# A change to a kernel

A Trainium2 kernel in raw Bass. Each change is traced through the code before it is run; then its result is given, and at the end why.

## The inputs

From the reference program:

~~~python
kernel_name = 'mk_adaln_d2_jaxref_r8_429ca6'
~~~

The reference program's inputs, by name, type and shape:

~~~text
L0_attn_x: float32 [32, 256, 128]
L0_attn_w_q: float32 [128, 128]
L0_attn_w_k: float32 [128, 128]
L0_attn_w_v: float32 [128, 128]
L0_attn_g_q: float32 [8]
L0_attn_g_k: float32 [8]
L0_attn_w_o: float32 [128, 128]
L0_attn_b_o: float32 [128]
L0_attn_gamma: float32 [128]
L0_attn_beta: float32 [128]
L0_ffn_controller: float32 [128, 32, 4]
L0_ffn_f1: float32 [128, 32, 4, 32]
L0_ffn_bias: float32 [32, 4, 32]
L0_ffn_f2: float32 [32, 4, 32, 128]
L0_c: float32 [32, 128]
L0_wmod: float32 [128, 768]
L1_attn_Wq: float32 [128, 128]
L1_attn_bq: float32 [128]
L1_attn_Wk: float32 [128, 128]
L1_attn_bk: float32 [128]
L1_attn_Wv: float32 [128, 128]
L1_attn_bv: float32 [128]
L1_attn_Wo: float32 [128, 128]
L1_attn_bo: float32 [128]
L1_ffn_w1_w: float32 [512, 128]
L1_ffn_w1_s: float32 [512]
L1_ffn_w2_w: float32 [512, 128]
L1_ffn_w2_s: float32 [512]
L1_ffn_h1_w: float32 [512, 512]
L1_ffn_h1_s: float32 [512]
L1_ffn_h2_w: float32 [512, 512]
L1_ffn_h2_s: float32 [512]
L1_ffn_w3_w: float32 [128, 512]
L1_ffn_w3_s: float32 [128]
L1_c: float32 [32, 128]
L1_wmod: float32 [128, 768]
~~~

## The kernel

This version passes the check below. Parts that the changes do not touch are left out, as marked.

~~~python
from contextlib import ExitStack
import numpy as np
import concourse.bass as bass
from concourse import mybir
F32 = mybir.dt.float32
F32R = mybir.dt.float32r
F16 = mybir.dt.float16
BF16 = mybir.dt.bfloat16
I32 = mybir.dt.int32
ALU = mybir.AluOpType
ACT = mybir.ActivationFunctionType
AX = mybir.AxisListType
P = 128
B = 32
T = 256
D = 128
TT = T // P
H = 16
HD = D // H
G = 4
MOD = 6 * D
LN_EPS = 1e-5
CHUNKS = 8
# ... lines 24 to 40 left out
def wait(eng, sem, n):
    if isinstance(n, int) and n <= 0:
        return
    eng.wait_ge(sem, n)
# ... lines 45 to 47 left out
def stepped(eng, first, last, pair_first, pair_count, step):
    for b in range(first, pair_first):
        step(b, b % 2)
    with eng.Fori(0, pair_count) as i:
        step(i * 2 + pair_first, pair_first % 2)
        step(i * 2 + (pair_first + 1), (pair_first + 1) % 2)
    for b in range(pair_first + 2 * pair_count, last + 1):
        step(b, b % 2)
# ... lines 56 to 58 left out
    def sb(name, shape, dt=F32):
        return ctx.enter_context(nc.sbuf_tensor("s1_" + name, shape, dt))
    modcol, ident, wqk, bqk, small = (sbuf[k] for k in ("modcol", "ident", "wqk1", "bqk1", "small_scores"))
    squared, most, moved, step = map(sem, ("squared", "most", "moved", "step"))
# ... lines 63 to 228 left out
def attention_0(nc, ctx, dram, sbuf, psum, following):
# ... lines 230 to 234 left out
    def sb(name, shape, dt=F32):
        return ctx.enter_context(nc.sbuf_tensor("a0_" + name, shape, dt))
    X, ident, ident16 = sbuf["X"], sbuf["ident"], sbuf["ident16"]
    vpad, probs = sbuf["vpad"], sbuf["probs"]
# ... lines 239 to 261 left out
    SC = [psum[:, 1024 * i:1024 * (i + 1)] for i in range(2)]
    PO = psum[:, 2048:2048 + UNIT]
    PT, PQ = psum[:, 2560:3072], psum[:, 3072:3584]
    PV, PL = PT[:, 0:T], PT[:, T:T + 64]
    PG, PP = psum[:, 3584:3840], psum[:, 3840:4096]
    PT16 = PT.bitcast(F16)
# ... lines 268 to 272 left out
    turned, hT_done, xnT_done, qk_psum, vl_psum = map(sem, ("turned", "hT", "xnT", "qk_psum", "vl_psum"))
    squares_done, norm2_done, newton, qkn_done, logits_done = map(sem, ("squares", "norm2", "newton", "qkn", "logits"))
    gate_in_done, gate_tanh_done, gates_done, values_done = map(sem, ("gate_in", "gate_tanh", "gates", "values"))
    hi_done, lo_done, key_stacked, query_stacked, qT_done, kT_done = map(
        sem, ("hi", "lo", "key_stacked", "query_stacked", "qT", "kT"))
    kstack_psum, qstack_psum, gates_psum = map(sem, ("kstack_psum", "qstack_psum", "gates_psum"))
    scores_ready, probs_ready, heads_done = map(sem, ("scores_ready", "probs_ready", "heads_done"))
    gT_done, oT_done, wo_done, projected, x_biased, x_done = map(
        sem, ("gT", "oT", "wo_gated", "projected", "x_biased", "x_done"))
# ... lines 282 to 293 left out
        return src[:, bass.ds(b * TT, TT), :] if not isinstance(b, int) else src[:, b * TT:(b + 1) * TT, :]
    def there(b):
        return not isinstance(b, int) or 0 <= b < B
# ... lines 297 to 303 stand in the diff
        sp.dma_start(mod_norm[p][:, :, :], rows_of(n, ROW_CA0, 2)).then_inc(mod_norm_loaded, 16)
        if isinstance(n, int) and n < FIRST:
# ... lines 306 to 315 left out
    def modulate(pool, n, p):
# ... lines 317 to 373 left out
    def run():
        with nc.Block() as block:
            @block.sync
            def _(sp):
# ... lines 378 to 381 left out
                def step(b, p):
                    if there(b + 4):
                        load(sp, b + 4, p)
                    if there(b + 1):
                        load_gate(b + 1, 1 - p)
# ... lines 387 to 390 left out
                load(sp, 3, 1)
                for dst, src in dram["experts_loads"]:
# ... lines 393 to 399 stand in the diff
                    pe.wait_ge(h_done, n + 1)
                    pe.wait_ge(xn_done, n + 1)
                    wait(pe, qT_done, n - 1)
                    for i, src in enumerate((h, xn)):
                        for t in range(TT):
                            last = nc.tensor.transpose(PT[:, (i * TT + t) * P:(i * TT + t + 1) * P], src[:, t, :], ident[:, :])
                    last.then_inc(turned, 1)
                def project_qk(n):
# ... lines 408 to 412 left out
                def project_logits_v(b, p):
                    pe.wait_ge(hT_done, up_to(b + 3))
# ... lines 415 to 419 left out
                    if there(b + 1):
                        for t in range(TT):
                            last = nc.tensor.matmul(PV[:, t * D:(t + 1) * D], hT[1 - p][:, t * P:(t + 1) * P], wv[:, :], start=True, stop=True)
                    last.then_inc(vl_psum, 1)
                def turn_keys(n, p):
                    pe.wait_ge(key_stacked, n + 1)
                    pe.wait_ge(values_done, n + 1)
# ... lines 427 to 433 left out
                def turn_queries(n, p):
                    pe.wait_ge(kT_done, n + 1)
# ... lines 436 to 442 left out
                def turn_gates(n, p):
                    pe.wait_ge(gates_done, n + 1)
                    wait(pe, gT_done, n)
                    wait(pe, x_done, n - 1)
# ... lines 447 to 449 left out
                def scores(b, p, c):
                    g, r0 = c // 2, c % 2 * 2
                    if c == 0:
                        pe.wait_ge(kT_done, b + 1)
                        pe.wait_ge(qT_done, b + 1)
                    wait(pe, probs_ready, b * CHUNKS + (c - 1))
                    for kb in range(TT):
                        for r in range(2):
                            rows = slice(32 * (r0 + r), 32 * (r0 + r) + 32)
                            last = nc.tensor.matmul(SC[c % 2][:, (TT * r + kb) * T:(TT * r + kb + 1) * T],
                                                    kT[p][rows, g, kb * P:(kb + 1) * P], qT[p][rows, g, :], start=True, stop=True)
                    last.then_inc(scores_ready, 1)
                def heads(b, p, g):
                    if g == 0:
                        wait(pe, oT_done, b)
                        pe.wait_ge(values_done, b + 1)
                    pe.wait_ge(probs_ready, b * CHUNKS + (2 * g + 2))
                    for kb in range(TT):
                        for r in range(G):
                            last = nc.tensor.matmul(PO[32 * r:32 * r + 32, :], vpad[p][:, kb, G * r + g, :],
                                                    probs[:, (2 * g + r // 2) % 4, r % 2, kb, 0:UNIT],
                                                    start=(g == 0 and kb == 0), stop=(g == G - 1 and kb == TT - 1))
                    last.then_inc(heads_done, 1)
                def project_out(n, p):
                    pe.wait_ge(oT_done, n + 1)
                    pe.wait_ge(wo_done, n + 1)
                    pe.wait_ge(gT_done, up_to(n + 2))
                    wait(pe, x_done, n)
                    for t in range(TT):
                        last = nc.tensor.matmul(PP[:, t * D:(t + 1) * D], oT[:, t * P:(t + 1) * P], wo_gated[p][:, :], start=True, stop=True)
                    last.then_inc(projected, 1)
# ... lines 481 to 514 left out
            def _(act):
# ... lines 516 to 519 left out
                def gate(n, p):
# ... lines 521 to 526 left out
                    wait(act, values_done, n)
# ... lines 528 to 537 left out
                def prob(b, c):
                    act.wait_ge(scores_ready, b * CHUNKS + (c + 1))
                    wait(act, heads_done, b * G + (c // 2 - 1))
# ... lines 541 to 543 left out
                def step(b, p):
                    for c in range(CHUNKS):
                        if there(b):
                            prob(b, c)
                        if c == 0 and there(b + 1):
                            gate(b + 1, 1 - p)
                        if c == 1 and there(b + 2):
                            square(b + 2)
                        if c == 5 and there(b):
                            gT_out(b)
# ... lines 554 to 585 left out
            def _(dve):
                def turned_out(n, p):
                    dve.wait_ge(turned, n + 1)
                    wait(dve, vl_psum, n)
                    nc.vector.tensor_copy(hT[p][:, :], PT[:, 0:T]).then_inc(hT_done, 1)
                    nc.vector.tensor_scalar(xnT[:, :], PT[:, T:2 * T], gammacol[:, :], betacol[:, :], ALU.mult, ALU.add).then_inc(xnT_done, 1)
# ... lines 592 to 654 left out
                def values(n, p):
                    dve.wait_ge(vl_psum, n + 2)
                    dve.wait_ge(gates_done, n + 1)
                    wait(dve, heads_done, n * G - G)
                    nc.vector.tensor_tensor(vdiag[p], PV.rearrange("p (a r d) -> p a r d", r=G, d=HD),
                                            gate_k[:, :].rearrange("p (a r) -> p a r", r=G).unsqueeze(3).broadcast_to([P, TT * G, G, HD]),
                                            ALU.mult).then_inc(values_done, 1)
                def keys_out(n, p):
                    dve.wait_ge(kstack_psum, n + 1)
                    wait(dve, scores_ready, n * CHUNKS - CHUNKS)
                    nc.vector.tensor_copy(kT[p][:, :, :].rearrange("p g k -> p (g k)"), PT16).then_inc(kT_done, 1)
                def queries_out(n, p):
                    dve.wait_ge(qstack_psum, n + 1)
                    wait(dve, scores_ready, n * CHUNKS - CHUNKS)
                    nc.vector.tensor_copy(qT[p][:, :, :].rearrange("p g k -> p (g k)"), PT16).then_inc(qT_done, 1)
                def heads_out(n):
                    dve.wait_ge(heads_done, n * G + G)
# ... lines 672 to 675 left out
                def residual(n):
                    dve.wait_ge(projected, n + 1)
                    dve.wait_ge(x_biased, n + 1)
                    nc.vector.tensor_tensor(tiles(n), tiles(n), PP.rearrange("p (t d) -> p t d", t=TT), ALU.add).then_inc(x_done, 1)
# ... lines 680 to 761 left out
def experts_opening(nc, ctx, dram, sbuf):
    def sem(name):
        return dram["semaphores"].enter_context(nc.semaphore("e_" + name))
    def sb(name, shape, dt=F32):
        return ctx.enter_context(nc.sbuf_tensor("e_" + name, shape, dt))
# ... lines 767 to 806 left out
    def modulate(dve, n):
# ... lines 808 to 815 left out
def experts_0(nc, ctx, dram, sbuf, psum, opening, following):
    def sem(name):
        return dram["semaphores"].enter_context(nc.semaphore("e_" + name))
    def sb(name, shape, dt=F32):
        return ctx.enter_context(nc.sbuf_tensor("e_" + name, shape, dt))
# ... lines 821 to 842 left out
    bank = [psum[:, 512 * i:512 * (i + 1)] for i in range(8)]
# ... lines 844 to 853 left out
    turned_back, givenT_dve, givenT_act, out_psum, delta_done, x_done = map(
# ... lines 855 to 875 left out
    with nc.Block() as block:
# ... lines 877 to 896 left out
        def _(pe):
            def turn(i):
# ... lines 899 to 1054 left out
        def turned_out(eng, copy, done, m, q):
# ... lines 1056 to 1116 left out
        def _(pool):
            def residual(n):
                wait(pool, delta_done, n + 1)
                nc.gpsimd.tensor_tensor(tiles(n), tiles(n), delta[n % 2][:, :, :], ALU.add).then_inc(x_done, 1)
# ... lines 1121 to 1146 left out
        def _(dve):
# ... lines 1148 to 1162 left out
            def gate(m, j):
                wait(dve, gates_loaded, 16 * CB_ * (m + 1))
                n = m * CB_ + j
                wait(dve, out_psum, n + 1)
                wait(dve, x_done, n - 1)
                nc.vector.tensor_tensor(delta[n % 2][:, :, :], B_OUT.rearrange("p (t d) -> p t d", t=TT),
                                        gates[:, j:j + 1, :].broadcast_to([P, TT, D]), ALU.mult).then_inc(delta_done, 1)
# ... lines 1170 to 1232 left out
def attention_1(nc, ctx, dram, sbuf, psum, with_max, ffn_opening):
# ... lines 1234 to 1238 left out
    def sb(name, shape, dt=F32):
        if name not in sbuf["a1"]:
            sbuf["a1"][name] = ctx.enter_context(nc.sbuf_tensor("a1_" + name, shape, dt))
        return sbuf["a1"][name]
# ... lines 1243 to 1254 left out
    probs = sb("probs", [P, 4, 2, TT, T])
# ... lines 1256 to 1258 left out
    SC = [psum[:, 1024 * i:1024 * (i + 1)] for i in range(2)]
    PO = psum[:, 2048:2560]
    PT, PQ = psum[:, 2560:3072], psum[:, 3072:3584]
    PV = PT[:, T:2 * T]
    PP = psum[:, 3584:4096]
    mod_gate_loaded = [sem(f"mod_gate_loaded{i}") for i in range(2)]
    stats_done, moments_done, vareps_done, rstd_done, xhat_done = map(sem, ("stats", "moments", "vareps", "rstd", "xhat"))
    turned, hT_done, qk_psum, qk_done, v_psum, values_done = map(sem, ("turned", "hT", "qk_psum", "qk", "v_psum", "values"))
    by_cos_done, rope_products, rope_done, hi_done, stacks_done = map(sem, ("by_cos", "rope_products", "rope", "hi", "stacks"))
    stacks_psum, even_out, odd_out = map(sem, ("stacks_psum", "even_out", "odd_out"))
    scores_ready, probs_ready, heads_done = map(sem, ("scores_ready", "probs_ready", "heads_done"))
    sums_done, recip_done, heads_tok_done = map(sem, ("sums", "recip", "heads_tok"))
    oT_done, projected, delta_done, x_biased, x_done = map(
# ... lines 1272 to 1287 left out
    if with_max:
# ... lines 1289 to 1292 left out
        max_psum, rowmax_done, max_hi, max_lo, max_turned, maxT_done, sel_loaded, sel_done = map(
# ... lines 1294 to 1300 left out
        def step(b, p):
            if not is_last(b, 1):
                load_gate(b + 1, 1 - p)
# ... lines 1304 to 1309 left out
    def tensor(pe):
        def turn(n):
# ... lines 1312 to 1316 left out
        def project_qk(n, p):
# ... lines 1318 to 1322 left out
        def project_v(n, p):
            pe.wait_ge(even_out, n * 2 + 2)
            for t in range(TT):
                last = nc.tensor.matmul(PV[:, t * D:(t + 1) * D], hT[p][:, t * P:(t + 1) * P], wv[:, :], start=True, stop=True)
            last.then_inc(v_psum, 1)
# ... lines 1328 to 1360 left out
        def scores(b, p, c):
# ... lines 1362 to 1378 left out
        def heads(b, p, g):
# ... lines 1380 to 1389 left out
            last.then_inc(heads_done, 1)
        def project_out(n):
            pe.wait_ge(oT_done, n + 1)
            wait(pe, delta_done, n)
            for t in range(TT):
                last = nc.tensor.matmul(PP[:, T + t * D:T + (t + 1) * D], oT[:, t * P:(t + 1) * P], wo[:, :], start=True, stop=True)
            last.then_inc(projected, 1)
# ... lines 1397 to 1431 left out
        pe.wait_ge(x_done, B)
    def scalar(act):
# ... lines 1434 to 1438 left out
        def stacks_out(n, p, k):
            act.wait_ge(stacks_psum, n * 4 + (STACK_ORDER.index(k) + 1))
            wait(act, scores_ready, n * CHUNKS - CHUNKS)
            dst = (kT if k == 1 else qT)[p]
            nc.scalar.copy(dst[:, 2:4, :].rearrange("p g k -> p (g k)"), PQ).then_inc(odd_out, 1)
        def prob(b, c):
            act.wait_ge(scores_ready, b * CHUNKS + (c + 1))
            wait(act, heads_done, b * G + (c // 2 - 1))
            nc.scalar.activation(probs[:, c % 4, :, :, :].rearrange("p r k q -> p (r k q)"), SC[c % 2], ACT.Exp,
                                 scale=float(np.float32(1.0) / np.sqrt(np.float32(HD))) / SPLIT_SCALE ** 2).then_inc(probs_ready, 1)
        def step(b, p):
            more = not is_last(b, 1)
            for c in range(CHUNKS):
                prob(b, c)
                if c == 0 and more:
                    stacks_out(b + 1, 1 - p, 1)
                if c == 2 and more:
                    stacks_out(b + 1, 1 - p, 3)
# ... lines 1457 to 1461 left out
    def gpsimd(pool):
        def norm(n):
# ... lines 1464 to 1469 left out
        def rotate(n):
            pool.wait_ge(qk_done, n + 1)
# ... lines 1472 to 1480 left out
        def step(b, p):
            bias_x(b, p)
            if not is_last(b, 3):
                norm(b + 3)
            if not is_last(b, 2):
                rotate(b + 2)
# ... lines 1487 to 1493 left out
    def vector(dve):
        def norm_a(n):
# ... lines 1496 to 1505 left out
        def norm_b(n):
# ... lines 1507 to 1511 left out
        def turned_out(n, p):
# ... lines 1513 to 1515 left out
            nc.vector.tensor_scalar(hT[p][:, :], PT[:, 0:T], mod(0, n), mod(1, n), ALU.mult, ALU.add).then_inc(hT_done, 1)
        def add_biases(n):
# ... lines 1518 to 1520 left out
            nc.vector.tensor_tensor(qk[:, :, :, :].rearrange("p t h d -> p t (h d)"), PQ.rearrange("p (t c) -> p t c", t=TT),
                                    bqk[:, :].unsqueeze(1).broadcast_to([P, TT, 2 * D]), ALU.add).then_inc(qk_done, 1)
        def cosines(n):
            dve.wait_ge(qk_done, n + 1)
            wait(dve, rope_done, n)
            nc.vector.tensor_tensor(by_cos[:, :, :, :], qk[:, :, :, :], table(0, 0, HD), ALU.mult).then_inc(by_cos_done, 1)
        def values(n, p):
            dve.wait_ge(v_psum, n + 1)
            wait(dve, heads_done, n * G - G)
            for s in range(2):
                def heads_of(ap):
                    return ap.rearrange("p (j r d) -> p j r d", r=G, d=HD)[:, :, 2 * s:2 * s + 2, :]
                last = nc.vector.tensor_tensor(vdiag[p][s], heads_of(PV), heads_of(bv[:, :]), ALU.add)
            last.then_inc(values_done, 1)
# ... lines 1535 to 1550 left out
        def stacks_out(n, p, k):
            dve.wait_ge(stacks_psum, n * 4 + (STACK_ORDER.index(k) + 1))
            wait(dve, scores_ready, n * CHUNKS - CHUNKS)
            dst = (kT if k == 0 else qT)[p]
            nc.vector.tensor_copy(dst[:, 0:2, :].rearrange("p g k -> p (g k)"), PT).then_inc(even_out, 1)
        def sums_out(n):
            dve.wait_ge(heads_done, n * G + G)
            wait(dve, heads_tok_done, n)
            nc.vector.transpose(by_token[:, :, :, :, :].rearrange("p s k i w -> p (s k i w)"), PO).then_inc(sums_done, 1)
        def divide(n):
            dve.wait_ge(sums_done, n + 1)
            wait(dve, heads_tok_done, n)
            nc.vector.reciprocal(recip[:, :, :, :].rearrange("p s k i -> p (s k i)"),
                                 by_token[:, :, :, :, HD].rearrange("p s k i -> p (s k i)")).then_inc(recip_done, 1)
            dve.wait_ge(recip_done, n + 1)
            wait(dve, oT_done, n)
            nc.vector.tensor_tensor(heads_out_tok[:, :, :, :, :].rearrange("p k s i d -> p s k i d"), by_token[:, :, :, :, 0:HD],
                                    recip[:, :, :, :].unsqueeze(4).broadcast_to([P, 2, T // 32, 2, HD]), ALU.mult).then_inc(heads_tok_done, 1)
# ... lines 1569 to 1572 left out
        def residual(n, p):
            dve.wait_ge(projected, n + 1)
            wait(dve, x_done, n)
            dve.wait_ge(mod_gate_loaded[p], n * 8 + (16 - 8 * p))
            nc.vector.tensor_tensor(delta[:, :, :], PP[:, T:2 * T].rearrange("p (t d) -> p t d", t=TT),
                                    mod_gate[p][:, 0:1, :].broadcast_to([P, TT, D]), ALU.mult).then_inc(delta_done, 1)
            dve.wait_ge(delta_done, n + 1)
            dve.wait_ge(x_biased, n + 1)
            nc.vector.tensor_tensor(tiles(n), tiles(n), delta[:, :, :], ALU.add).then_inc(x_done, 1)
        def maxima(b):
            for c in range(CHUNKS):
                t, r0, g0 = c // G, c // 2 % 2 * 2, c % 2 * 2
                dve.wait_ge(max_psum, b * CHUNKS + (c + 1))
# ... lines 1586 to 1590 left out
            dve.wait_ge(rowmax_done, b * CHUNKS + CHUNKS)
# ... lines 1592 to 1597 left out
            wait(dve, scores_ready, b * CHUNKS)
            nc.vector.tensor_copy(maxT[:, :], SC[0][:, 0:T]).then_inc(maxT_done, 1)
        def step(b, p):
# ... lines 1601 to 1614 left out
            if not first:
                divide(b - 1)
# ... lines 1617 to 1620 left out
            if more:
                values(b + 1, 1 - p)
            if norms:
                norm_b(b + 3)
            if projects:
                split(b + 2)
            if not first:
                residual(b - 1, 1 - p)
# ... lines 1629 to 1639 left out
        if with_max:
            dve.wait_ge(sel_loaded, 16)
            nc.vector.tensor_copy(sel[:, :, :], sbuf["sel_loaded"][:, :, :]).then_inc(sel_done, 1)
        norm_a(0)
        norm_b(0)
        turned_out(0, 0)
        norm_a(1)
        norm_b(1)
# ... lines 1648 to 1650 left out
        turned_out(1, 1)
        norm_a(2)
        stacks_out(0, 0, 0)
        stacks_out(0, 0, 2)
        values(0, 0)
        add_biases(1)
        cosines(1)
        norm_b(2)
        split(1)
        stepped(dve, 0, B - 1, 1, 14, step)
        sums_out(B - 1)
        divide(B - 1)
        oT_out(B - 1)
        residual(B - 1, 1)
        ffn_opening["vector"](dve)
    return {"sync": sync, "tensor": tensor, "scalar": scalar, "gpsimd": gpsimd, "vector": vector}
def attention_1_opening(nc, ctx, dram, sbuf, psum):
    shared = ("v_psum", "values", "kstack_psum", "qstack_psum", "kT", "qT")
# ... lines 1669 to 1672 left out
    def sb(name, shape, dt=F32):
        sbuf["a1"][name] = ctx.enter_context(nc.sbuf_tensor("a1_" + name, shape, dt))
        return sbuf["a1"][name]
# ... lines 1676 to 1684 left out
    PT, PQ = psum[:, 2560:3072], psum[:, 3072:3584]
    stats_done, moments_done, vareps_done, rstd_done, xhat_done = map(sem, ("stats", "moments", "vareps", "rstd", "xhat"))
    turned, hT_done, qk_psum, qk_done, v_psum, values_done = map(sem, ("turned", "hT", "qk_psum", "qk", "v_psum", "values"))
    by_cos_done, rope_products, rope_done, hi_done, lo_done = map(sem, ("by_cos", "rope_products", "rope", "hi", "lo"))
    ones_set, key_stacked, query_stacked = map(sem, ("ones_set", "key_stacked", "query_stacked"))
    kstack_psum, qstack_psum, kT_done, qT_done = map(sem, ("kstack_psum", "qstack_psum", "kT", "qT"))
    def tile(b, t):
        return X[:, bass.ds(b * TT + t, 1), :] if not isinstance(b, int) else X[:, b * TT + t:b * TT + t + 1, :]
    def mod(j, b):
        return modcol[:, j, bass.ds(b, 1)] if not isinstance(b, int) else modcol[:, j, b:b + 1]
    def table(i, lo, hi):
# ... lines 1696 to 1703 stand in the diff
    def project_qk(pe, n, p):
        pe.wait_ge(hT_done, n + 1)
        wait(pe, kT_done, n - 1)
# ... lines 1707 to 1709 left out
    def norm(pool, n):
# ... lines 1711 to 1716 left out
    def rotate(pool, n):
        pool.wait_ge(qk_done, n + 1)
# ... lines 1719 to 1722 left out
    def norm_a(dve, n):
# ... lines 1724 to 1733 left out
    def norm_b(dve, n):
# ... lines 1735 to 1739 left out
    def turned_out(dve, n, p):
# ... lines 1741 to 1743 left out
        nc.vector.tensor_scalar(hT[p][:, :], PT[:, 0:T], mod(0, n), mod(1, n), ALU.mult, ALU.add).then_inc(hT_done, 1)
    def add_biases(dve, n):
# ... lines 1746 to 1748 left out
        nc.vector.tensor_tensor(qk[:, :, :, :].rearrange("p t h d -> p t (h d)"), PQ.rearrange("p (t c) -> p t c", t=TT),
                                bqk[:, :].unsqueeze(1).broadcast_to([P, TT, 2 * D]), ALU.add).then_inc(qk_done, 1)
    def cosines(dve, n):
        dve.wait_ge(qk_done, n + 1)
# ... lines 1753 to 1765 left out
    def high(eng, copy, n, p):
        eng.wait_ge(rope_done, n + 1)
        wait(eng, qstack_psum, n - 1)
        wait(eng, kstack_psum, n - 1)
# ... lines 1770 to 1783 left out
    return {"hT": hT, "stack": stack, "turn": turn, "project_qk": project_qk, "norm": norm, "rotate": rotate,
            "norm_a": norm_a, "norm_b": norm_b, "turned_out": turned_out, "add_biases": add_biases, "cosines": cosines,
            "rotated": rotated, "high": high, "low": low, "double_keys": double_keys, "fill_ones": fill_ones, "double_queries": double_queries}
def attention_1_bounded(nc, ctx, dram, sbuf, psum, ffn_opening, opening):
# ... lines 1788 to 1794 left out
    def sb(name, shape, dt=F32):
        if name not in sbuf["a1"]:
            sbuf["a1"][name] = ctx.enter_context(nc.sbuf_tensor("a1_" + name, shape, dt))
        return sbuf["a1"][name]
# ... lines 1799 to 1801 left out
    wo_gated = [sb(f"wo_gated{i}", [P, D]) for i in range(2)]
    hT, stack = opening["hT"], opening["stack"]
    hT.append(sb("hT1", [P, T]))
# ... lines 1805 to 1818 stand in the diff
    key_stacked, query_stacked = map(sem, ("key_stacked", "query_stacked"))
    zeroed, ones_done = map(sem, ("zeroed", "ones"))
    kstack_psum, qstack_psum, kT_done, qT_done = map(sem, ("kstack_psum", "qstack_psum", "kT", "qT"))
    scores_ready, probs_ready, heads_done = map(sem, ("scores_ready", "probs_ready", "heads_done"))
    sums_done, recip_done, heads_tok_done = map(sem, ("sums", "recip", "heads_tok"))
    oT_done, wo_done, projected, x_biased, x_done = map(
        sem, ("oT", "wo_gated", "projected", "x_biased", "x_done"))
# ... lines 1826 to 1832 left out
               else src[b:b + 1, ROW_GA1:ROW_GA1 + 2, :])
        return src.rearrange("o r d -> (o r d)").partition_broadcast(P)
# ... lines 1835 to 1841 stand in the diff
            wait(sp, wo_done, n - 1)
            sp.dma_start(mod_gate[p][:, :, :], gate_rows(n)).then_inc(mod_gate_loaded[p], 16)
        def step(b, p):
            if there(b + 1):
                load_gate(b + 1, 1 - p)
# ... lines 1847 to 1869 stand in the diff
                    src = stack[p][:, 0, t * H + G * g:t * H + G * (g + 1), :, :].rearrange("p h s d -> p (h s d)")
                    last = nc.tensor.transpose(PT16[:, g * T + t * P:g * T + (t + 1) * P], src, ident16[:, :])
            last.then_inc(qstack_psum, 1)
        def scores(b, p, c):
            g, r0 = c // 2, c % 2 * 2
            if c == 0:
                pe.wait_ge(kT_done, b + 1)
                pe.wait_ge(qT_done, b + 1)
            wait(pe, probs_ready, b * CHUNKS + (c - 1))
            for kb in range(TT):
                for r in range(2):
                    rows = slice(32 * (r0 + r), 32 * (r0 + r) + 32)
                    last = nc.tensor.matmul(SC[c % 2][:, (TT * r + kb) * T:(TT * r + kb + 1) * T],
                                            kT[p][rows, g, kb * P:(kb + 1) * P], qT[p][rows, g, :], start=True, stop=True)
            last.then_inc(scores_ready, 1)
        def heads(b, p, g):
            s = g // 2
            if g == 0:
                wait(pe, sums_done, b)
                pe.wait_ge(values_done, b + 1)
            pe.wait_ge(probs_ready, b * CHUNKS + (2 * g + 2))
# ... lines 1891 to 1897 stand in the diff
            pe.wait_ge(oT_done, n + 1)
            pe.wait_ge(wo_done, n + 1)
            wait(pe, x_done, n)
            for t in range(TT):
# ... lines 1902 to 1938 stand in the diff
            if i == 0:
                act.wait_ge(dram["ffn_loaded"], 16 * len(dram["ffn_loads"]))
            part = slice(i * WEIGHTS // PIECES, (i + 1) * WEIGHTS // PIECES)
# ... lines 1942 to 1955 stand in the diff
        every(act, step)
    def gpsimd(pool):
        def gate(n, p):
            pool.wait_ge(mod_gate_loaded[p], n * 8 + (16 - 8 * p))
            wait(pool, projected, n - 1)
            nc.gpsimd.tensor_tensor(wo_gated[p][:, :], wo[:, :], mod_gate[p][:, 0, :], ALU.mult).then_inc(wo_done, 1)
            pool.wait_ge(xhat_done, n + 1)
# ... lines 1963 to 1982 stand in the diff
            v = vpad[i]
            nc.gpsimd.memset(v[:, :, :, :], 0.0).then_inc(zeroed, 1)
# ... lines 1985 to 1990 left out
    def vector(dve):
        def values(n, p):
# ... lines 1993 to 1995 left out
            wait(dve, heads_done, n * G - G)
            for s in range(2):
                def heads_of(ap):
                    return ap.rearrange("p (j r d) -> p j r d", r=G, d=HD)[:, :, 2 * s:2 * s + 2, :]
                last = nc.vector.tensor_tensor(vdiag[p][s], heads_of(PV), heads_of(bv[:, :]), ALU.add)
            last.then_inc(values_done, 1)
        def keys_out(n, p):
            dve.wait_ge(kstack_psum, n + 1)
            wait(dve, scores_ready, n * CHUNKS - CHUNKS)
            nc.vector.tensor_copy(kT[p][:, :, :].rearrange("p g k -> p (g k)"), PQ16).then_inc(kT_done, 1)
        def queries_out(n, p):
            dve.wait_ge(qstack_psum, n + 1)
            wait(dve, scores_ready, n * CHUNKS - CHUNKS)
            nc.vector.tensor_copy(qT[p][:, :, :].rearrange("p g k -> p (g k)"), PT16).then_inc(qT_done, 1)
        def sums_out(n):
            dve.wait_ge(heads_done, n * G + G)
            wait(dve, heads_tok_done, n)
            nc.vector.transpose(by_token[:, :, :, :, :].rearrange("p s k i w -> p (s k i w)"), PO).then_inc(sums_done, 1)
        def divide(n):
            dve.wait_ge(sums_done, n + 1)
            wait(dve, heads_tok_done, n)
            nc.vector.reciprocal(recip[:, :, :, :].rearrange("p s k i -> p (s k i)"),
                                 by_token[:, :, :, :, HD].rearrange("p s k i -> p (s k i)")).then_inc(recip_done, 1)
            dve.wait_ge(recip_done, n + 1)
            wait(dve, oT_done, n)
            nc.vector.tensor_tensor(heads_out_tok[:, :, :, :, :].rearrange("p k s i d -> p s k i d"), by_token[:, :, :, :, 0:HD],
                                    recip[:, :, :, :].unsqueeze(4).broadcast_to([P, 2, T // 32, 2, HD]), ALU.mult).then_inc(heads_tok_done, 1)
# ... lines 2023 to 2026 left out
        def residual(n):
            dve.wait_ge(projected, n + 1)
            dve.wait_ge(x_biased, n + 1)
            nc.vector.tensor_tensor(tiles(n), tiles(n), PP[:, T:2 * T].rearrange("p (t d) -> p t d", t=TT), ALU.add).then_inc(x_done, 1)
        def first_step():
            opening["turned_out"](dve, 1, 1)
            opening["norm_a"](dve, 2)
            opening["add_biases"](dve, 1)
            values(0, 0)
            keys_out(0, 0)
            queries_out(0, 0)
            opening["cosines"](dve, 1)
            opening["norm_b"](dve, 2)
# ... lines 2040 to 2088 stand in the diff
FTT = FT // P
FB = FT // T
NT = B * T // FT
# ... lines 2092 to 2097 left out
def ffn_1_opening(nc, ctx, dram, sbuf, psum):
# ... lines 2099 to 2101 left out
    def sb(name, shape, dt=F32):
        sbuf["ffn"][name] = ctx.enter_context(nc.sbuf_tensor("ffn_" + name, shape, dt))
        return sbuf["ffn"][name]
# ... lines 2105 to 2123 left out
    def norm_a(dve, n):
# ... lines 2125 to 2134 left out
    def norm(pool, n):
# ... lines 2136 to 2141 left out
    def norm_b(dve, n):
# ... lines 2143 to 2147 left out
    def turn(pe, n):
# ... lines 2149 to 2153 left out
    def modulate(dve, n, split):
# ... lines 2155 to 2184 left out
def ffn_1(nc, ctx, dram, sbuf, psum, split, opening):
# ... lines 2186 to 2190 left out
    def sb(name, shape, dt=F32):
        if name not in sbuf["ffn"]:
            sbuf["ffn"][name] = ctx.enter_context(nc.sbuf_tensor("ffn_" + name, shape, dt))
        return sbuf["ffn"][name]
# ... lines 2195 to 2202 left out
    bank = [psum[:, 512 * i:512 * (i + 1)] for i in range(8)]
# ... lines 2204 to 2208 left out
    y_done, turned_back, x_done = sem("y"), sem("turned_back"), sem("x_done")
# ... lines 2210 to 2219 left out
    def make_low(eng, subtract, layer, n, k):
        eng.wait_ge(hi_done[layer], n * blocks[layer] + (k + 1))
        eng.wait_ge(full_done[layer], n * blocks[layer] + (k + 1))
        wait(eng, psum_done[layer], n * sums[layer])
# ... lines 2224 to 2227 left out
    def pair(m):
# ... lines 2229 to 2236 left out
    def sync(sp):
        def store(n):
            sp.wait_ge(x_done, n + 1)
# ... lines 2240 to 2244 left out
    def tensor(pe):
# ... lines 2246 to 2257 left out
        def turn(n):
            wait(pe, x_done, n - 3)
# ... lines 2260 to 2312 left out
    def scalar(act):
# ... lines 2314 to 2317 left out
        def gate(n, m):
            act.wait_ge(psum_done[0], n * KH + (m + 1))
            wait(act, gated_done, n * KH + (m - 1))
            nc.scalar.activation(tanh[:, m % 2, :], pair(m)[0], ACT.Tanh, scale=scales[:, 0, m:m + 1]).then_inc(tanh_done, 1)
# ... lines 2322 to 2376 left out
    def vector(dve):
# ... lines 2378 to 2380 left out
        def gate(n, m):
            dve.wait_ge(tanh_done, n * KH + (m + 1))
            wait(dve, full_done[1], n * KH + (m - 1))
            nc.vector.scalar_tensor_tensor(out=gated[:, m % 2, :], in0=tanh[:, m % 2, :], scalar=1.0, in1=pair(m)[0],
                                           op0=ALU.add, op1=ALU.mult).then_inc(gated_done, 1)
            dve.wait_ge(gated_done, n * KH + (m + 1))
            wait(dve, psum_done[1], n * KH)
            nc.vector.scalar_tensor_tensor(out=full[1][:, m, :], in0=pair(m)[1], scalar=scales[:, 1, m:m + 1],
                                           in1=gated[:, m % 2, :], op0=ALU.mult, op1=ALU.mult).then_inc(full_done[1], 1)
# ... lines 2390 to 2396 left out
        def residual(n):
            dve.wait_ge(turned_back, n + 1)
            nc.vector.tensor_tensor(tiles(n), tiles(n), bank[6].rearrange("p (t d) -> p t d", t=FTT), ALU.add).then_inc(x_done, 1)
# ... lines 2400 to 2428 left out
def adaln_program(nc, ins, out):
    with ExitStack() as ctx:
        def sb(name, shape, dt=F32):
            return ctx.enter_context(nc.sbuf_tensor(name, shape, dt))
        psum_all = ctx.enter_context(nc.psum_tensor("psum_all", [P, 8 * 512], F32))
        psum = psum_all[:, :]
        X = sb("X", [P, B * TT, D])
        sbuf = {
            "X": X, "ident": sb("ident", [P, P]), "ident16": sb("ident16", [P, P], F16),
            "modcol": sb("modcol", [P, 5, B]), "minus_half": sb("minus_half", [P, 8]),
            "eps": sb("eps", [P, 8]), "biases": sb("biases", [P, 3]),
            "small_scores": sb("small_scores", [1, 1], I32), "exact_weights": sb("exact_weights", [1, 1], I32),
        }
# ... lines 2442 to 2474 left out
        with ExitStack() as layer:
            def sbe(name, shape, dt=F32):
                return layer.enter_context(nc.sbuf_tensor(name, shape, dt))
# ... lines 2478 to 2508 left out
        with ExitStack() as layer:
            def sb2(name, shape, dt=F32):
                return layer.enter_context(nc.sbuf_tensor(name, shape, dt))
# ... lines 2512 to 2518 left out
            ffn_opening = ffn_1_opening(nc, layer, dram, sbuf, psum)
# ... lines 2520 to 2608 left out
~~~

## The check

Each version is built for the chip and then run in the instruction-level simulator with its race detector on. The run must end, and the outputs must be finite and agree with the reference within bounds. A version can fail by a data race, a semaphore race, a deadlock, NaN or inf, wrong values, a read of memory that it has not written, or a refusal by the build. The simulator fills memory that was never written with NaN and refuses most reads of bytes that still belong to an earlier tile.

## Change 1, to the kernel above

~~~diff
--- before.py
+++ after.py
@@ -297,7 +297,8 @@
     def up_to(n):
         return min(n, B) if isinstance(n, int) else n
     def every(eng, step):
-        stepped(eng, -3, B + 1, 4, 12, step)
+        for b in range(-3, B + 2):
+            step(b, b % 2)
     def load(sp, n, p):
         wait(sp, h_done, n - 1)
         wait(sp, mod_norm_loaded, n * 16)
@@ -393,7 +394,8 @@
                     sp.dma_start(dst, src).then_inc(dram["experts_loaded"], 16)
                 for n in range(HB):
                     following["load"](sp, n)
-                stepped(sp, 0, B - 1, 4, 12, step)
+                for b in range(B):
+                    step(b, b % 2)
             @block.tensor
             def _(pe):
                 def turn(n):
@@ -1696,8 +1698,7 @@
         return rope[:, i, :, lo:hi].unsqueeze(2).broadcast_to([P, TT, 2 * H, hi - lo])
     def turn(pe, n):
         pe.wait_ge(xhat_done, n + 1)
-        wait(pe, values_done, n - 1)
-        wait(pe, qT_done, n - 1)
+        wait(pe, qT_done, 1 if n == 2 else n - 2)
         for t in range(TT):
             last = nc.tensor.transpose(PT[:, t * P:(t + 1) * P], xhat[:, t, :], ident[:, :])
         last.then_inc(turned, 1)
@@ -1805,14 +1806,17 @@
     stack.append(sb("stack16_1", [P, 2, TT * H, 4, HD], F16))
     qT = [sb(f"qT16_{i}", [P, G, T], F16) for i in range(2)]
     kT = [sb(f"kT16_{i}", [P, G, T], F16) for i in range(2)]
-    probs = sb("probs", [P, 4, 2, TT, T])
+    early, late, last_two = sb("probs", [P, 4, 2, TT, T]), sb("probs_late", [P, 2, 2, TT, T]), sbuf["sel_loaded"]
+    probs = [early[:, c, :, :, :].rearrange("p r k q -> p (r k) q") for c in range(4)]
+    probs += [late[:, c, :, :, :].rearrange("p r k q -> p (r k) q") for c in range(2)]
+    probs += [last_two[:, c * H // 2:(c + 1) * H // 2, :].rearrange("p (a h) q -> p a (h q)", h=2) for c in range(2)]
     by_token, recip = sb("by_token", [P, 2, T // 32, 2, 16]), sb("recip", [P, 2, T // 32, 2])
     heads_out_tok, oT = sb("heads_tok", [P, T // 32, 2, 2, HD]), sb("oT", [P, T])
     SC = [psum[:, 1024 * i:1024 * (i + 1)] for i in range(2)]
     PO = psum[:, 2048:2560]
     PT, PQ = psum[:, 2560:3072], psum[:, 3072:3584]
-    PV = PT[:, T:2 * T]
     PP = psum[:, 3584:4096]
+    PV = PP[:, 0:T]
     PT16, PQ16 = PT.bitcast(F16), PQ.bitcast(F16)
     mod_gate_loaded = [sem(f"mod_gate_loaded{i}") for i in range(2)]
     xhat_done, hT_done, qk_done, v_psum, values_done = map(sem, ("xhat", "hT", "qk", "v_psum", "values"))
@@ -1835,7 +1839,8 @@
     def there(b):
         return not isinstance(b, int) or 0 <= b < B
     def every(eng, step):
-        stepped(eng, -1, B + 1, 4, 12, step)
+        for b in range(-1, B + 2):
+            step(b, b % 2)
     def sync(sp):
         def load_gate(n, p):
             wait(sp, x_biased, n - 1)
@@ -1847,23 +1852,25 @@
         load_gate(0, 0)
         for dst, src in dram["ffn_loads"]:
             sp.dma_start(dst, src).then_inc(dram["ffn_loaded"], 16)
-        stepped(sp, 0, B - 1, 4, 12, step)
+        for b in range(B):
+            step(b, b % 2)
     def tensor(pe):
         def project_v(n, p):
-            pe.wait_ge(hT_done, n + 2 if not (isinstance(n, int) and n + 2 > B) else B)
+            pe.wait_ge(hT_done, n + 1)
+            wait(pe, values_done, n)
             for t in range(TT):
                 last = nc.tensor.matmul(PV[:, t * D:(t + 1) * D], hT[p][:, t * P:(t + 1) * P], wv[:, :], start=True, stop=True)
             last.then_inc(v_psum, 1)
         def turn_keys(n, p):
             pe.wait_ge(key_stacked, n + 1)
-            pe.wait_ge(qk_done, n + 2 if not (isinstance(n, int) and n + 2 > B) else B)
+            pe.wait_ge(qk_done, min(n + 2, B))
             for t in range(TT):
                 for g in range(G):
                     src = stack[p][:, 1, t * H + G * g:t * H + G * (g + 1), :, :].rearrange("p h s d -> p (h s d)")
                     last = nc.tensor.transpose(PQ16[:, g * T + t * P:g * T + (t + 1) * P], src, ident16[:, :])
             last.then_inc(kstack_psum, 1)
         def turn_queries(n, p):
-            pe.wait_ge(values_done, n + 1)
+            pe.wait_ge(hT_done, min(n + 3, B) if n else 2)
             pe.wait_ge(query_stacked, n + 1)
             for t in range(TT):
                 for g in range(G):
@@ -1891,7 +1898,7 @@
             for kb in range(TT):
                 for r in range(G):
                     last = nc.tensor.matmul(PO[32 * r:32 * r + 32, s * T:(s + 1) * T], vpad[p][:, kb, G * r + g, :],
-                                            probs[:, (2 * g + r // 2) % 4, r % 2, kb, :],
+                                            probs[2 * g + r // 2][:, r % 2 * TT + kb, :],
                                             start=(g % 2 == 0 and kb == 0), stop=(g % 2 == 1 and kb == TT - 1))
             last.then_inc(heads_done, 1)
         def project_out(n, p):
@@ -1902,37 +1909,41 @@
                 last = nc.tensor.matmul(PP[:, T + t * D:T + (t + 1) * D], oT[:, t * P:(t + 1) * P], wo_gated[p][:, :], start=True, stop=True)
             last.then_inc(projected, 1)
         def step(b, p):
-            for pair in range(CHUNKS // 2):
-                if there(b):
-                    scores(b, p, 2 * pair)
-                    scores(b, p, 2 * pair + 1)
-                if pair == 0:
-                    if isinstance(b, int) and b == 0:
-                        opening["turn"](pe, 2)
-                    if there(b - 1):
-                        heads(b - 1, 1 - p, G - 1)
-                    if there(b + 2):
-                        opening["project_qk"](pe, b + 2, p)
-                    if there(b + 1):
-                        project_v(b + 1, 1 - p)
-                elif there(b):
-                    heads(b, p, pair - 1)
-                if pair == 1 and there(b + 1):
-                    turn_keys(b + 1, 1 - p)
-                if pair == 2 and there(b + 1):
-                    turn_queries(b + 1, 1 - p)
-                if pair == 3:
-                    if there(b - 1):
-                        project_out(b - 1, 1 - p)
-                    if isinstance(b, int) and b == -1:
-                        pass
-                    elif there(b + 3):
-                        opening["turn"](pe, b + 3)
-                    elif b == B - 2:
-                        pe.wait_ge(kT_done, B)
-                        ffn_opening["turn"](pe, 0)
-                    elif b == B - 1:
-                        ffn_opening["turn"](pe, 1)
+            if there(b):
+                scores(b, p, 0)
+                scores(b, p, 1)
+            if there(b + 2):
+                opening["project_qk"](pe, b + 2, p)
+            if there(b + 1):
+                project_v(b + 1, 1 - p)
+            if b >= 0 and there(b + 3):
+                opening["turn"](pe, b + 3)
+            if b == B - 1:
+                pe.wait_ge(kT_done, B)
+                ffn_opening["turn"](pe, 0)
+            if there(b):
+                scores(b, p, 2)
+                scores(b, p, 3)
+            if there(b - 1):
+                heads(b - 1, 1 - p, 2)
+                heads(b - 1, 1 - p, 3)
+            if there(b):
+                scores(b, p, 4)
+                scores(b, p, 5)
+            if there(b + 1):
+                turn_keys(b + 1, 1 - p)
+                turn_queries(b + 1, 1 - p)
+            if b == -1:
+                opening["turn"](pe, 2)
+            if there(b - 2):
+                project_out(b - 2, p)
+            if b == B - 1:
+                ffn_opening["turn"](pe, 1)
+            if there(b):
+                scores(b, p, 6)
+                scores(b, p, 7)
+                heads(b, p, 0)
+                heads(b, p, 1)
         every(pe, step)
     def scalar(act):
         def round_weights(act, i):
@@ -1942,14 +1953,14 @@
             nc.scalar.copy(sbuf["weights_r"][:, part], sbuf["weights"][:, part])
         def prob(b, c):
             act.wait_ge(scores_ready, b * CHUNKS + (c + 1))
-            wait(act, heads_done, b * G + (c // 2 - 1))
-            nc.scalar.activation(probs[:, c % 4, :, :, :].rearrange("p r k q -> p (r k q)"), SC[c % 2], ACT.Exp,
+            wait(act, heads_done, b * G - G + (c // 2 + 1))
+            nc.scalar.activation(probs[c].rearrange("p a q -> p (a q)"), SC[c % 2], ACT.Exp,
                                  scale=float(np.float32(1.0) / np.sqrt(np.float32(HD))) / SPLIT_SCALE ** 2).then_inc(probs_ready, 1)
         def step(b, p):
             for c in range(CHUNKS):
                 if there(b):
                     prob(b, c)
-                if c == 5 and there(b + 2):
+                if c == 4 and there(b + 2):
                     opening["high"](act, nc.scalar.copy, b + 2, p)
             if isinstance(b, int) and 0 <= b < PIECES:
                 round_weights(act, b)
@@ -1963,20 +1974,22 @@
             nc.gpsimd.tensor_tensor(tiles(n), tiles(n), mod_gate[p][:, 1:2, :].broadcast_to([P, TT, D]),
                                     ALU.add).then_inc(x_biased, 1)
         def step(b, p):
-            if there(b + 3):
-                opening["norm"](pool, b + 3)
+            if b == -1:
+                opening["norm"](pool, 2)
+            if there(b + 2):
+                opening["rotate"](pool, b + 2)
+            if there(b + 4):
+                opening["norm"](pool, b + 4)
             elif b == B - 3:
                 ffn_opening["norm"](pool, 0)
             elif b == B - 2:
                 ffn_opening["norm"](pool, 1)
             elif b == B - 1:
                 ffn_opening["low"](pool, 0)
-            if there(b + 2):
-                opening["rotate"](pool, b + 2)
-            if isinstance(b, int) and b == -1:
+            if b == -1:
                 padding(1)
-            if there(b):
-                gate(b, p)
+            if there(b - 1):
+                gate(b - 1, 1 - p)
             if there(b + 2):
                 opening["double_queries"](pool, b + 2, p)
         def padding(i):
@@ -2040,49 +2053,48 @@
             opening["rotated"](dve, 1)
             opening["low"](dve, 1, 1)
             opening["double_keys"](dve, 1, 1)
+            opening["turned_out"](dve, 2, 0)
+            opening["norm_a"](dve, 3)
+            opening["norm_b"](dve, 3)
         def step(b, p):
-            if isinstance(b, int) and b == -1:
+            if b == -1:
                 first_step()
                 return
             if there(b + 2):
-                opening["turned_out"](dve, b + 2, p)
-            if there(b - 2):
-                residual(b - 2)
-            if there(b + 3):
-                opening["norm_a"](dve, b + 3)
-            elif isinstance(b, int) and b in (B - 3, B - 2):
-                ffn_opening["norm_a"](dve, b - (B - 3))
-            if there(b - 1):
-                sums_out(b - 1)
-            if isinstance(b, int) and b == B - 1:
-                ffn_opening["modulate"](dve, 0, True)
-            if there(b + 2):
                 opening["add_biases"](dve, b + 2)
-            if there(b + 1):
-                values(b + 1, 1 - p)
-            if there(b + 2):
                 opening["cosines"](dve, b + 2)
             if there(b + 3):
-                opening["norm_b"](dve, b + 3)
-            elif isinstance(b, int) and b == B - 3:
-                ffn_opening["norm_b"](dve, 0)
-            elif isinstance(b, int) and b == B - 1:
+                opening["turned_out"](dve, b + 3, 1 - p)
+            if there(b + 4):
+                opening["norm_a"](dve, b + 4)
+            elif b in (B - 3, B - 2):
+                ffn_opening["norm_a"](dve, b - (B - 3))
+            elif b == B - 1:
+                ffn_opening["modulate"](dve, 0, True)
                 ffn_opening["norm_b"](dve, 1)
-            if there(b + 1):
-                keys_out(b + 1, 1 - p)
-            if there(b - 1):
-                divide(b - 1)
             if there(b + 2):
                 opening["rotated"](dve, b + 2)
             if there(b - 1):
+                sums_out(b - 1)
+            if there(b + 1):
+                values(b + 1, 1 - p)
+                keys_out(b + 1, 1 - p)
+                queries_out(b + 1, 1 - p)
+            if there(b - 1):
+                divide(b - 1)
+            if there(b - 2):
+                residual(b - 2)
+            if there(b - 1):
                 oT_out(b - 1)
-            if there(b + 1):
-                queries_out(b + 1, 1 - p)
             if there(b + 2):
                 opening["low"](dve, b + 2, p)
                 opening["double_keys"](dve, b + 2, p)
             elif b == B - 2:
                 ffn_opening["scales_out"](dve)
+            if there(b + 4):
+                opening["norm_b"](dve, b + 4)
+            elif b == B - 3:
+                ffn_opening["norm_b"](dve, 0)
         every(dve, step)
     return {"sync": sync, "tensor": tensor, "scalar": scalar, "gpsimd": gpsimd, "vector": vector}
 FT = 512
~~~

### Trace

1. Hunks in order.
   - `every` in attention_0, and the sync loop: `stepped` becomes a full Python unroll. Indices are the same.
   - Opening `turn`: drops the `values_done` wait; the `qT_done` count becomes 1 for n==2, else n-2. Touches PT (bank 5).
   - `probs`: eight slots from `early`, `late` and `sel_loaded`.
   - `PV` moves from `PT[:, T:2*T]` (bank 5) to `PP[:, 0:T]`. PP is psum 3584:4096, which is bank 7.
   - `project_v`: waits `hT_done` n+1 and `values_done` n. `turn_queries`: its `values_done` wait is gone and `hT_done` stands instead.
   - `heads`, `prob`: index eight slots, with a new `heads_done` count.
   - PE, ACT, Pool and DVE `step`: reordered. `project_out` stays at b-2 in program terms, gate at b-1, turn and norm run earlier.

2. Unrolling. -3 to B+1 and -1 to B+1 are the ranges `stepped` covered: 4 + 2*12 = 28, then the tail. Parity b % 2 is right for negative b in Python. This closes.

3. Probs slots. `prob(b, c)` overwrites slot c, last read by `heads(b-1, c//2)`. That head raises `heads_done` to 4(b-1)+c//2+1. The wait is `b * G - G + (c // 2 + 1)`, the same number. For b=0 the counts are -3..0 and `wait` returns at once. Heads group g reads slots 2g and 2g+1 after `probs_ready` 8b+2g+2. Both halves are written by then. The shape of `sel_loaded` is in left-out lines. Growth is one tensor of 2*2*2*256*4 = 8192 bytes per partition, and the total cannot be formed.

4. Does the reorder deadlock? Middle trip b=10.
   - PE: scores 0,1; `project_qk(12)`; `project_v(11)` needs hT_done 12 and values_done 11 (DVE step 9); `turn(13)` needs xhat 14, which DVE issues in step 9, and qT_done 11 (DVE step 9).
   - DVE: `add_biases(12)`, cosines, `turned_out(13)` after PE's turn, then `rotated(12)`, `sums_out(9)` after `heads(9,3)`. PE issues that head after scores 2,3.
   - `prob(10,4)` needs `heads(9,2)`, issued before scores 4.
   - `turn_queries(11)` needs hT_done 13+1 = 14, from `turned_out(13)`, already behind the turn.
   - `project_out(8)` needs oT_done 9 (DVE step 9), wo_done 9 (Pool step 9) and x_done 8 (`residual(7)`, DVE step 9).

   No cycle appears. First trip b=-1: PE runs project_qk(1), project_v(0), turn_keys(0), turn_queries(0) with hT_done 2, then turn(2) with qT_done 1. DVE `first_step` runs turned_out(1), values(0), keys_out(0), queries_out(0), and only then turned_out(2). Consistent.

5. Bank 5 after PV left. `turn(b+3)` overwrites PT. The last reader, `queries_out(b)`, gives qT_done b+1 = n-2. `turned_out(b+2)` is covered by hT_done b+3 in `project_qk(b+2)`. `turn_queries(b+1)` overwrites PT after `turned_out(b+3)` through hT_done b+4. Covered, and the tail min(...,B) has no later turned_out of this layer to cover. The ffn turn(0) at b=31 sits before scores 2, and its own waits are left out.

6. Bank 7 now has two writers and two readers. PE writes `PV` = [0:256] and `PP[:, T:]` = [256:512]. DVE `values` reads the first, `residual` the second. The Trainium skill's PSUM page says that a TensorE write and a VectorE read on one bank and quadrant at once collide even at disjoint columns, so all four need ordering by bank.

7. Is `project_out(b-2)` ordered after `values(b+1)` has read? Take b=10: `project_out(8)` against `values(11)`. Its waits are oT_done 9, wo_done 9 and x_done 8. Earlier PE waits in step 10:
   - kT_done 11, qT_done 11: DVE step 9.
   - values_done 11 in `project_v(11)`: that is values(10), not 11.
   - hT_done 14: `turned_out(13)`, issued in DVE step 10 before `values(11)`.
   - key_stacked 12, query_stacked 12, qk_done 13: earlier than `values(11)`.
   - probs_ready up to 84: `prob(10,3)`, which needs scores and `heads(9,1)`.

   The removed `pe.wait_ge(values_done, n + 1)` in `turn_queries` would give exactly this edge here. DVE reaches `values(11)` after `sums_out(9)`, released by `heads(9,3)`. PE then passes through scores 4,5, the turns and `project_out(8)` without waiting for it.

8. The reverse direction: does `values(11)` wait on `project_out(8)`? It waits v_psum 12 and heads_done 40, from `project_v(11)` and `heads(9,3)`, both issued before `project_out(8)`. The pair is unordered both ways.

9. The second pair: `residual(8)` reads bank 7 in DVE step 10, after `values(11)` and `queries_out(11)`. PE step 11 writes bank 7 in `project_v(12)`, waiting hT_done 13 and values_done 12. Scores of step 11 wait kT_done and qT_done 12, and `project_qk(13)` waits hT_done 14. All these increments are issued in DVE before `residual(8)`. Nothing waits x_done 9 there, so this pair is open too.

10. Could disjoint columns be harmless to the check? The task lists a PSUM bank conflict under the race class. The old `project_v` waited hT_done n+2, although `turned_out` read only `PT[:, 0:T]` and PV wrote the other half. In attention_0, `turn_gates` waits `x_done` n-1 although PG and PP hold disjoint columns of bank 7. Those waits have a reason only if ordering is by bank.

11. Values otherwise: every matmul here with `start=True, stop=True` in bank 7 overwrites, so the cleared written-bits lose no sum. PO accumulation keeps its start on g even and stop on g odd, with groups 0,1 then 2,3 in separate halves. `sums_done` b at g==0 needs `sums_out(b-1)`, which precedes in DVE step b. No wrong value appears.

12. Weighing: slots, counts and the queue order hold, and no cycle appears. Bank 7 is shared without an edge between `project_out(b-2)` and `values(b+1)`, and between `project_v(b+2)` and `residual(b-2)`. The first pair is met earliest, at b=2: `project_out(0)` against `values(3)`. The forecast is a data race by PSUM bank conflict. The remaining doubt is whether the detector reports a pair that the timing keeps apart.

Verdict before the run: it fails with a data race (chance of passing: 24 in 100).

### Result

The version failed with a data race.

~~~text
PsumBankConflict: PSUM bank conflict (core 0): DVE READ(psum_all) and the earlier PE WRITE(psum_all) both use PSUM bank 7, partitions 0-31, and nothing orders them: the earlier instruction is PE instruction #5343 and engine DVE is only synchronized with PE instructions through #5318.
Prior Instruction I-14791 :  PE Matmult wait:S[a1_wo_gated]>=1 out=[dt.float32@psum_all_set+3840:[[4096, 128], [1, 128]]] in=[dt.float32@a1_wo_gated0_set:[[128, 128], [1, 128]], dt.float32@a1_oT_set:[[256, 128], [1, 128]]] start_tensor_calc=True stop_tensor_calc=True tile_size=(128, 128) tile_position=(0, 0) 
Current Instruction I-23457 : DVE TensorTensor wait:S[a1_heads_done]>=8 out=[dt.float32@vpad1_1_set:[[1024, 128], [128, 8], [48, 2], [1, 8]]] in=[dt.float32@psum_all_set+3584:[[4096, 128], [32, 8], [1, 16]], dt.float32@bv1_set:[[256, 128], [32, 8], [1, 16]]] op=AluOpType.add 
~~~

## Trying a fix

Steps 7 and 8 found it: `heads_done>=8` marks DVE's `values(3)`, PE #5343 belongs to `project_out(0)`, and DVE is synchronized only through #5318. `project_out` must wait for `values`; for step 9's second pair, `project_v` must wait for `residual`.

~~~diff
--- before.py
+++ after.py
@@ -1859,4 +1859,5 @@
             pe.wait_ge(hT_done, n + 1)
             wait(pe, values_done, n)
+            wait(pe, x_done, n - 3)
             for t in range(TT):
                 last = nc.tensor.matmul(PV[:, t * D:(t + 1) * D], hT[p][:, t * P:(t + 1) * P], wv[:, :], start=True, stop=True)
@@ -1906,4 +1907,5 @@
             pe.wait_ge(wo_done, n + 1)
             wait(pe, x_done, n)
+            pe.wait_ge(values_done, min(n + 4, B))
             for t in range(TT):
                 last = nc.tensor.matmul(PP[:, T + t * D:T + (t + 1) * D], oT[:, t * P:(t + 1) * P], wo_gated[p][:, :], start=True, stop=True)
~~~

In step b, `project_out(b-2)` now waits for `values(b+1)`, count n+4 capped at B; `project_v(b+2)` in the next step waits for `residual(b-2)`, count n-3. Both DVE instructions need only PE work queued before the new waits, so no cycle is expected. The remaining risk is a fault in the left-out ffn opening or its reordered tail that the early stop hid; that risk looks smaller than the chance of a pass. Chance of passing: 84 in 100.

The patched version passed the check.

The run confirms that with both waits the version passes (not run on a chip). The patch cures the fault and keeps the change; `project_out(b-2)` gives up its overlap with `values(b+1)`. The wait taken out of `turn_queries` would order that pair too, earlier in PE's queue. The `project_v` hunk was not tested alone. "need only PE work" is too narrow: `residual` also waits `x_biased`, from Pool. The first waits of `values` stand in lines left out, so that no cycle arises rests on the run rather than on the printed code alone.

## Why change 1 failed

The rule, from the message and the Trainium skill's PSUM page, is one bank and quadrant whatever the columns. In the passing kernel `PV` lay in bank 5, so `values` never touched bank 7. By that page an actual overlap raises an error and can return wrong data, so on a chip the kernel could end with an error and wrong values (not run).

The trace in hindsight. The forecast was right. Step 7 decided it, with step 8 closing the reverse direction; the pair that step 12 names is the pair in the message.

One false step: step 1 says "`project_out` stays at b-2 in program terms". The old step called `project_out(b - 1, 1 - p)`; the change moved it to `project_out(b - 2, p)`. The gate did not stay either: it moved from `gate(b, p)` to `gate(b - 1, 1 - p)`. Later steps used the right indices. Step 10 also rests on a PSUM bank conflict being listed under the race class, which the check as printed does not do: it names a data race and a semaphore race, and no bank conflict.

The result settles step 12's doubt about whether the detector reports the pair. Step 9's second pair, `residual(8)` against `project_v(12)`, has no reported failure of its own; the patched version orders it, with `x_done` 9. Steps 3 and 5 left the shape of `sel_loaded` and the ffn turn's waits open because those lines are left out.

To carry over. When a PSUM view moves into a bank that is already in use, list every access of every engine to that bank, whatever the columns, and find for each cross-engine pair that shares a quadrant a wait, or a chain of waits, that orders it one way or the other, above all where the same edit removes a wait such as the one on `values_done`.
